# A change to a kernel

A Trainium2 kernel in raw Bass. Each change is traced through the code before it is run; then its result is given, and at the end why.

## The inputs

From the reference program:

~~~python
kernel_name = 'mk_decoder_postln_d4_seqx_r8_2b7f1e'
~~~

The reference program's inputs, by name, type and shape:

~~~text
x: float32 [8, 56, 256]
ctx_512: float32 [8, 1500, 64]
L0_attn_Wq: float32 [256, 2048]
L0_attn_Wk: float32 [256, 1024]
L0_attn_Wv: float32 [256, 1024]
L0_attn_Wg: float32 [256, 8]
L0_attn_Wc: float32 [2048, 256]
L0_attn_bc: float32 [256]
L0_xattn_Wq: float32 [2048, 256]
L0_xattn_w_kc_q: float32 [16, 128, 192]
L0_xattn_w_kc_kv: float32 [16, 128, 64]
L0_xattn_W_qr: float32 [16, 192, 64]
L0_xattn_W_kr: float32 [16, 64, 64]
L0_xattn_Wo: float32 [256, 2048]
L0_ffn_w_router: float32 [256, 128]
L0_ffn_w_gate: float32 [256, 1024]
L0_ffn_w_up: float32 [256, 1024]
L0_ffn_w_down: float32 [128, 256]
L0_ffn_amplitudes: float32 [128, 8, 2]
L0_ffn_expert_scale: float32 [128]
L0_ffn_shared_w_gate: float32 [256, 256]
L0_ffn_shared_w_up: float32 [256, 256]
L0_ffn_shared_w_down: float32 [256, 256]
L1_attn_q_weight: float32 [256, 256]
L1_attn_k_weight: float32 [256, 256]
L1_attn_v_weight: float32 [256, 256]
L1_attn_o_weight: float32 [256, 256]
L1_attn_q_bias: float32 [256]
L1_attn_k_bias: float32 [256]
L1_attn_v_bias: float32 [256]
L1_attn_o_bias: float32 [256]
L1_xattn_Wq: float32 [256, 256]
L1_xattn_Wkv_expand: float32 [512, 64]
L1_xattn_Wout: float32 [256, 256]
L1_ffn_router_w: float32 [16, 256]
L1_ffn_router_bias: float32 [16]
L1_ffn_Wu: float32 [16, 256, 128]
L1_ffn_Wg: float32 [16, 256, 128]
L1_ffn_Wd: float32 [16, 128, 256]
L1_ffn_Su: float32 [1, 256, 256]
L1_ffn_Sg: float32 [1, 256, 256]
L1_ffn_Sd: float32 [1, 256, 256]
L2_attn_q_w: float32 [256, 256]
L2_attn_kv_w: float32 [128, 256]
L2_attn_c_w: float32 [256, 256]
L2_xattn_Wq: float32 [2048, 256]
L2_xattn_w_kc_q: float32 [16, 128, 192]
L2_xattn_w_kc_kv: float32 [16, 128, 64]
L2_xattn_W_qr: float32 [16, 192, 64]
L2_xattn_W_kr: float32 [16, 64, 64]
L2_xattn_Wo: float32 [256, 2048]
L2_ffn_gate_w: float32 [8, 256]
L2_ffn_w_gate: float32 [8, 128, 256]
L2_ffn_w_up: float32 [8, 128, 256]
L2_ffn_w_down: float32 [8, 256, 128]
L2_ffn_sh_gate: float32 [256, 256]
L2_ffn_sh_up: float32 [256, 256]
L2_ffn_sh_down: float32 [256, 256]
L2_ffn_se_gate_w: float32 [1, 256]
L3_attn_norm_w: float32 [256]
L3_attn_wq: float32 [2048, 256]
L3_attn_wk: float32 [2048, 256]
L3_attn_wv: float32 [2048, 256]
L3_attn_wo: float32 [256, 2048]
L3_attn_qA: float32 [16, 256]
L3_attn_qB: float32 [2048, 16]
L3_attn_kA: float32 [16, 256]
L3_attn_kB: float32 [2048, 16]
L3_attn_vA: float32 [16, 256]
L3_attn_vB: float32 [2048, 16]
L3_attn_oA: float32 [16, 2048]
L3_attn_oB: float32 [256, 16]
L3_xattn_Wq: float32 [2048, 256]
L3_xattn_w_kc_q: float32 [16, 128, 192]
L3_xattn_w_kc_kv: float32 [16, 128, 64]
L3_xattn_W_qr: float32 [16, 192, 64]
L3_xattn_W_kr: float32 [16, 64, 64]
L3_xattn_Wo: float32 [256, 2048]
L3_ffn_router_w: float32 [8, 256]
L3_ffn_wg: float32 [8, 256, 176]
L3_ffn_wu: float32 [8, 256, 176]
L3_ffn_wd: float32 [8, 176, 256]
L3_ffn_sg: float32 [256, 352]
L3_ffn_su: float32 [256, 352]
L3_ffn_sd: float32 [352, 256]
~~~

## The kernel

This version passes the check below. Parts that the changes do not touch are left out, as marked.

~~~python
import concourse.bass as bass
from concourse import mybir
from contextlib import ExitStack
F32 = mybir.dt.float32
ALU = mybir.AluOpType
ACT = mybir.ActivationFunctionType
AX = mybir.AxisListType
B, T, D = 8, 56, 256
TP = 64
NT = B * T
J = B // 2
KT = D // 128
L, LC, LT = 1500, 64, 12
# ... lines 14 to 17 left out
        self.handle = handle
        self.base = 0
        self.n = 0
    def next(self):
        self.n += 1
        return self.handle, 1
    def at(self, k):
        return self.base + k
    def last(self):
        return self.base + self.n
class Core:
# ... lines 29 to 48 left out
    def at(self, off, n, parts=128):
        assert off + n <= ARENA, (off, n)
        return self.arena[0:parts, off:off + n]
# ... lines 52 to 79 left out
def norm_vector(c, s, dve, last):
# ... lines 81 to 93 left out
    for j in range(J):
        c.nc.vector.tensor_scalar(c.x_tok[:, j, :], c.x_tok[:, j, :], c.mv[:, j, 0:1], c.rstd[:, j:j + 1],
                                       ALU.subtract, ALU.mult).then_inc(*s.x_normed.next())
# ... lines 97 to 118 left out
def norm_store(c, s, sp, out):
    rows = out.rearrange("(j h) t d -> h t j d", h=2)
    sp.wait_ge(s.x_normed.handle, s.x_normed.at(J))
    stored = s.sem("stored")
    for h in range(2):
        sp.dma_start(rows[h], c.x_tok[h * TP:h * TP + T, :, :]).then_inc(stored.handle, 16)
# ... lines 125 to 142 left out
def l0_attention(c, prefetch):
# ... lines 144 to 201 left out
    with nc.Block(no_gpsimd_drain=True) as block:
# ... lines 203 to 209 left out
        def _(pool):
# ... lines 211 to 218 left out
            for g in range(GH):
# ... lines 220 to 222 left out
                for h in range(2):
                    nc.gpsimd.tensor_tensor(diag[g % 2][:, h], c.ident[0:2 * T, 0:2 * T].unsqueeze(1).broadcast_to([2 * T, J, 2 * T]),
                                            rsum[:, :, h].unsqueeze(2).broadcast_to([2 * T, J, 2 * T]), ALU.mult).then_inc(*diag_in.next())
        @block.tensor
        def _(pe):
# ... lines 228 to 233 left out
            for n, (kind, i) in enumerate(banks):
# ... lines 235 to 238 left out
                if kind == "context":
# ... lines 240 to 244 left out
                    continue
# ... lines 246 to 354 left out
        def _(dve):
# ... lines 356 to 362 left out
            nc.vector.scalar_tensor_tensor(out=lg2, in0=lg3, scalar=-2.0, in1=lg, op0=ALU.mult, op1=ALU.add).then_inc(*lg_in.next())
# ... lines 364 to 370 left out
            nc.vector.tensor_tensor(masked, lg.rearrange("p j g -> p g j").unsqueeze(3).broadcast_to([128, GH, J, T]),
                                         tri.rearrange("p (a b t) -> p a b t", a=1, b=1).broadcast_to([128, GH, J, T]),
                                         ALU.mult).then_inc(*masked_in.next())
            dve.wait_ge(masked_in.handle, masked_in.last())
            for n in range(0, NB, 2):
                dve.wait_ge(projected.handle, projected.at(n + 1))
                nc.vector.tensor_copy(*copy_out(n)).then_inc(*out_dve.next())
                if n in ROTATE_AT:
# ... lines 379 to 385 left out
                    for lo, hi in ((0, LC // 2), (LC // 2, 0)):
                        nc.vector.tensor_tensor(flipped[:, :, :, lo:lo + LC // 2], x[:, :, :, hi:hi + LC // 2],
                                                sn[:, :, :, lo:lo + LC // 2], ALU.mult).then_inc(*s.dve_chain.next())
                    dve.wait_ge(s.dve_chain.handle, s.dve_chain.last())
                    nc.vector.tensor_tensor(x, x, co, ALU.mult).then_inc(*s.dve_chain.next())
# ... lines 391 to 397 left out
            nc.vector.tensor_tensor(g3, g3, causal.unsqueeze(1).broadcast_to([128, GH * J, T]), ALU.mult).then_inc(*s.dve_chain.next())
            dve.wait_ge(s.dve_chain.handle, s.dve_chain.last())
            g4 = gate.rearrange("p (g j o t) -> p g j o t", g=GH, j=J, o=1)
            def weights(g):
# ... lines 402 to 404 left out
                nc.vector.tensor_tensor(a[g % 2].rearrange("p (j r t) -> p j r t", j=J, r=2),
                                             square[g % 2].rearrange("p (j r t) -> p j r t", j=J, r=2),
                                             g4[:, g].broadcast_to([128, J, 2, T]), ALU.mult).then_inc(*a_in.next())
# ... lines 408 to 415 left out
            def divide(g):
                dve.wait_ge(weighed.handle, weighed.at(g + 1))
                if g >= 2:
                    dve.wait_ge(projected_y.handle, projected_y.at(g - 1))
                for h in range(2):
                    dve.wait_ge(rn_in.handle, rn_in.at(2 * g + h + 1))
                    nc.vector.tensor_tensor(
                        yT[g % 2].rearrange("p r (j h) t -> p h j r t", h=2)[:, h, :, :, 0:T],
                        c.ps[:, 2 + h, 0:NT].rearrange("p (j r t) -> p j r t", j=J, r=2),
                        rnorm[:, h].rearrange("p (j r t) -> p j r t", j=J, r=2), ALU.mult).then_inc(*y_in.next())
            dve.wait_ge(padded.handle, padded.at(4))
            weights(0)
            for g in range(GH + 1):
                if g < GH:
                    invert(g)
                if g >= 1:
                    divide(g - 1)
                if g + 1 < GH:
                    weights(g + 1)
            norm_vector(c, s, dve, False)
NH, DQ, DH = 16, 192, 96
UNITS = NH * T // 128
def X_WEIGHTS(c, o, tag):
    if "rope" in o:
        q = {"kcq": (tag + "_kcq", c.at(o["kcq"], 3072)), "rope": ("q_rope", c.at(o["rope"], 4 * T, DH))}
    else:
        q = {"kcq": (tag + "_kcqT", c.at(o["kcq"], 4096, DH))}
    return {**q, "Wq": (tag + "_Wq", c.at(o["Wq"], 4096)),
            "Wqr": (tag + "_Wqr", c.at(o["Wqr"], 3072, 64)), "Wkr": (tag + "_Wkr", c.at(o["Wkr"], 1024, 64)),
            "kckv": (tag + "_kckv", c.at(o["kckv"], 1024)), "Wo": (tag + "_Wo", c.at(o["Wo"], 4096))}
X_AT = {"Wqr": 0, "Wkr": 3072, "Wq": 4096, "kcq": 8192, "kckv": 11264, "Wo": 12288, "QZ": 16384, "CT": 19968,
        "C": 23616, "Z": 25664, "buf": 27712, "rope": 36000, "PT": 0, "P": 6144, "RB": 12288}
X3_AT = {"Wq": 4096, "kcq": 8192, "Wqr": 24100, "Wkr": 36424, "kckv": 0, "Wo": 12288, "QZ": 16384, "CT": 19968,
         "C": 27648, "Z": 1024, "buf": 29696, "PT": 0, "P": 6144, "RB": 12288}
HALF = NH * T // 2
SPLIT = UNITS // 2
def cross_attention(c, name, o, rope, now, prefetch):
    nc, s = c.nc, Stage(c, name)
    if rope:
        wq = c.at(o["Wq"], 4096).rearrange("p (k h m) -> p k h m", k=KT, h=NH)
        kcq = c.at(o["kcq"], 3072).rearrange("p (h q) -> p h q", h=NH)
        tab = c.at(o["rope"], 4 * T, DH).rearrange("p (i t) -> p i t", i=4)
    else:
        wqT = c.at(o["Wq"], 4096).rearrange("p (h n) -> p h n", h=NH)
        kcqT = c.at(o["kcq"], 4096, DH).rearrange("p (e h m) -> p e h m", e=2, h=NH)
    wqr = c.at(o["Wqr"], 3072, 64).rearrange("p (h q) -> p h q", h=NH)
    wkr = c.at(o["Wkr"], 1024, 64).rearrange("p (h d) -> p h d", h=NH)
    kckv = c.at(o["kckv"], 1024).rearrange("p (h d) -> p h d", h=NH)
    wo = c.at(o["Wo"], 4096).rearrange("p (h n) -> p h n", h=NH)
    q2 = c.at(o["QZ"], J * NH * T).rearrange("p (j h t) -> p j h t", j=J, h=NH)
    cm = c.at(o["C"], 2048).rearrange("p (h n) -> p h n", h=8)
    z = c.at(o["Z"], 2048, DH).rearrange("p (h e d) -> p h e d", h=NH, e=2)
    buf = o["buf"]
    qhk = [c.at(buf + i * NT, NT) for i in range(2)]
    prod = [[c.at(buf + (2 + 4 * n + i) * NT, NT, DH) for i in range(4)] for n in range(2)]
    rot = [[c.at(buf + (10 + 2 * n + i) * NT, NT, DH) for i in range(2)] for n in range(4)]
    kz = [c.at(buf + 256 * i, 256).rearrange("p (h d) -> p h d", h=4) for i in range(2)]
    fold = [c.at(buf + 512 + 512 * i, 512).rearrange("p (k h d) -> p k h d", k=KT, h=4) for i in range(2)]
    ctxT = c.at(o["CT"], B * (HALF + TP - T)).rearrange("p (b q) -> p b q", b=B)
    pT = [c.at(o["PT"] + i * LT * 256, LT * 256, LP).rearrange("p (l e q) -> p l e q", l=LT, e=2) for i in range(2)]
    probs = [[c.at(o["P"] + (2 * i + e) * L, L) for e in range(2)] for i in range(2)]
    held = [c.at(o["RB"] + 128 * i, 128) for i in range(2)]
    low, total, inv = (c.sb_small[:, 8 * n:8 * n + 8].rearrange("p (i e) -> p i e", e=2) for n in range(3))
    peak = c.sb_small[:, 24:48].rearrange("p (i e k) -> p i e k", e=2, k=3)
    both = c.ps[:, 0:6, :].rearrange("p (k e) n -> p e k n", e=2)
    wide_mm, wide_in = s.sem("wide_mm"), s.sem("wide_in")
    kz_mm, kz_in, fold_mm, fold_in = s.sem("kz_mm"), s.sem("kz_in"), s.sem("fold_mm"), s.sem("fold_in")
    hk_mm, hk_in, big_mm, prod_in, rot_in, lat_mm, lat_in = (
        s.sem(x) for x in ("hk_mm", "hk_in", "big_mm", "prod_in", "rot_in", "lat_mm", "lat_in"))
    scored = [s.sem("scored_%d" % k) for k in range(3)]
    exped, recip, normed = ([s.sem(x + "_%d" % e) for e in range(2)] for x in ("exped", "recip", "normed"))
    maxed, lowered, turned_a, turned_b, a_in, b_in, late_in, pv_mm, kept, ct_in, ct_last = (
        s.sem(x) for x in ("maxed", "lowered", "turned_a", "turned_b", "a_in", "b_in", "late_in", "pv_mm", "kept", "ct_in", "ct_last"))
    padded = s.sem("padded")
    NU = J * UNITS
    steps = ([("Z", 0), ("Z", 1), ("C", 0), ("Z", 2), ("C", 1), ("Z", 3), ("C", 2), ("C", 3)] if rope else
             [("Z", 0), ("Z", 1), ("Z", 2), ("Z", 3), ("C", 0), ("C", 1), ("C", 2), ("C", 3)])
    def z_step(h):
        return steps.index(("Z", h // 4)) + 1
    def turn_bank(i, e, k):
        return 6 + (7 * i + 4 * e + k) % 2
    def weigh_bank(i):
        return 6 + (7 * (i + 1) + (3 if i + 1 < NU else 0)) % 2
    def parts(u):
        if u == SPLIT:
            return [(0, 0, 0, 64), (1, 1, 0, 64), (0, 1, 64, 128), (1, 0, 64, 128)]
        return [(0, 0, 0, 128), (1, 1, 0, 128)] if u < SPLIT else [(1, 0, 0, 128), (0, 1, 0, 128)]
    def placed(i):
        return 2 * (i + 1) + 2 * ((i + UNITS - SPLIT) // UNITS)
    with nc.Block(no_gpsimd_drain=True) as block:
        @block.sync
        def _(sp):
            for group, items in now:
                c.load(sp, group, items)
            sp.wait_ge(wide_in.handle, wide_in.at(8))
            sp.wait_ge(lat_in.handle, lat_in.at(4 * NH // 2))
# ... lines 512 to 517 stand in the diff
                    if h >= 4:
                        pool.wait_ge(lat_mm.handle, lat_mm.at((h - 2) // 2))
                    for e in range(2):
                        pool.wait_ge(prod_in.handle, prod_in.at(4 * h + 3 + e))
# ... lines 522 to 533 stand in the diff
            def arrived(group):
                pe.wait_ge(c.loaded[name + group].handle, 16 * c.expect[name + group])
            arrived("_first")
            def wide(n):
                kind, g = steps[n]
                if n >= 2:
                    pe.wait_ge(wide_in.handle, wide_in.at(n - 1))
                if kind == "Z":
                    for h in range(4 * g, 4 * g + 4):
                        for e in range(2):
                            m = nc.tensor.matmul(c.ps[0:DH, n % 2, ((h % 4) * 2 + e) * 64:((h % 4) * 2 + e + 1) * 64],
                                                 wqr[:, h, e * DH:(e + 1) * DH], wkr[:, h, :], start=True, stop=True)
                else:
                    for i in range(2):
                        for e in range(2):
                            h = 2 * g + i + 8 * e
                            m = nc.tensor.matmul(c.ps[e * 64:(e + 1) * 64, n % 2, i * D:(i + 1) * D], kckv[:, h, :],
                                                 wo[:, h, :], start=True, stop=True)
                m.then_inc(*wide_mm.next())
            def first(h):
                if h >= 2:
                    pe.wait_ge(hk_in.handle, hk_in.at(h - 1))
                for k in range(KT):
                    m = nc.tensor.matmul(c.ps[:, 2 + h % 2, 0:NT], wq[:, k, h, :], c.x_feat[:, k, :, 0:T],
                                         start=(k == 0), stop=(k == KT - 1))
                m.then_inc(*hk_mm.next())
            def second(h):
                pe.wait_ge(hk_in.handle, hk_in.at(h + 1))
                for e in range(2):
                    if h > 0:
                        pe.wait_ge(prod_in.handle, prod_in.at(4 * (h - 1) + 2 * (e + 1)))
                    m = nc.tensor.matmul(c.ps[0:DH, 4 + e, 0:NT], kcq[:, h, e * DH:(e + 1) * DH], qhk[h % 2],
                                         start=True, stop=True)
                    m.then_inc(*big_mm.next())
            def third(p):
                pe.wait_ge(rot_in.handle, rot_in.at(4 * p + 4))
                pe.wait_ge(wide_in.handle, wide_in.at(z_step(2 * p)))
                if p >= 2:
                    pe.wait_ge(lat_in.handle, lat_in.at(4 * (p - 1)))
                for e in range(2):
                    for r in range(2):
                        h = 2 * p + r
                        m = nc.tensor.matmul(c.ps[r * 64:(r + 1) * 64, 6 + p % 2, 0:NT], z[:, h, e, :], rot[h % 4][e],
                                             start=(e == 0), stop=(e == 1), skip_group_check=True)
                m.then_inc(*lat_mm.next())
            def fold_kz(g):
                pe.wait_ge(wide_in.handle, wide_in.at(z_step(4 * g)))
                if g >= 2:
                    pe.wait_ge(kz_in.handle, kz_in.at(g - 1))
                for h in range(4 * g, 4 * g + 4):
                    for e in range(2):
                        m = nc.tensor.matmul(c.ps[:, 2 + g % 2, (h % 4) * 64:(h % 4 + 1) * 64], kcqT[:, e, h, :],
                                             z[:, h, e, :], start=(e == 0), stop=(e == 1))
                m.then_inc(*kz_mm.next())
            def fold_wq(g):
                pe.wait_ge(kz_in.handle, kz_in.at(g + 1))
                if g >= 2:
                    pe.wait_ge(fold_in.handle, fold_in.at(g - 1))
                for k in range(KT):
                    for h in range(4 * g, 4 * g + 4):
                        at = k * 256 + (h % 4) * 64
                        m = nc.tensor.matmul(c.ps[:, 4 + g % 2, at:at + 64], wqT[:, h, k * 128:(k + 1) * 128],
                                             kz[g % 2][:, h % 4, :], start=True, stop=True)
                m.then_inc(*fold_mm.next())
            def folded(p):
                pe.wait_ge(fold_in.handle, fold_in.at(p // 2 + 1))
                if p >= 2:
                    pe.wait_ge(lat_in.handle, lat_in.at(4 * (p - 1)))
                for k in range(KT):
                    m = nc.tensor.matmul(c.ps[:, 6 + p % 2, 0:NT], fold[p // 2 % 2][:, k, 2 * (p % 2):2 * (p % 2) + 2, :],
                                         c.x_feat[:, k, :, 0:T], start=(k == 0), stop=(k == KT - 1))
                m.then_inc(*lat_mm.next())
            def score(i, k):
                if i > 0 and k == 0:
                    for e in range(2):
                        pe.wait_ge(exped[e].handle, exped[e].at(i))
                j, u = i // UNITS, i % UNITS
                q = q2[:, j, :, :].rearrange("p h t -> p (h t)")[:, u * 128:(u + 1) * 128]
                for e in range(2):
                    nc.tensor.matmul(both[:, e, k, 0:4 * LP], q[e * 64:(e + 1) * 64],
# ... lines 614 to 655 left out
            def turn(i, e, k):
                if k == 0:
                    pe.wait_ge(normed[e].handle, normed[e].at(i + 1))
# ... lines 659 to 664 left out
                if e == 1 and k == 1 and i > 0:
                    pe.wait_ge(kept.handle, kept.at(i))
                if e == 1 and k == 2:
                    pe.wait_ge(b_in.handle, b_in.at(i + 1))
                for l in range(4):
                    m = nc.tensor.transpose(c.ps[0:LP, turn_bank(i, e, k), l * 128:(l + 1) * 128],
                                            probs[i % 2][e][:, (4 * k + l) * LP:(4 * k + l + 1) * LP], c.ident[:])
                m.then_inc(*(turned_b if e else turned_a).next())
            def weigh(i):
                j, u = i // UNITS, i % UNITS
                if i + 1 < NU:
# ... lines 676 to 679 left out
                for l in range(LT):
                    for r, e, lo, hi in parts(u):
                        m = nc.tensor.matmul(y[r * 64:(r + 1) * 64, lo:hi], c.ctx_pos[:, j, l, e, :],
                                             pT[i % 2][:, l, e, lo:hi], start=(l == 0 and lo == 0),
                                             stop=(l == LT - 1), skip_group_check=True)
                m.then_inc(*pv_mm.next())
            def project(j):
                for e in range(2):
                    pe.wait_ge(exped[e].handle, exped[e].at(NU))
                pe.wait_ge(ct_in.handle, ct_in.at(placed(min(UNITS * (j + 1), NU - 1) - 1)))
# ... lines 690 to 692 left out
                for h in range(8):
                    for e in range(2):
                        m = nc.tensor.matmul(c.ps[e * 64:(e + 1) * 64, j // 2, (j % 2) * D:(j % 2 + 1) * D],
                                             ctxT[:, 2 * j + e, h * T:h * T + TP], cm[:, h, :],
# ... lines 697 to 699 left out
            for i in range(1, NU):
# ... lines 701 to 710 left out
            for k in range(3):
                turn(NU - 1, 0, k)
            project(0)
            weigh(NU - 2)
            project(1)
            for k in range(3):
                turn(NU - 1, 1, k)
            project(2)
            weigh(NU - 1)
# ... lines 720 to 722 left out
        def _(act):
            nc.scalar.activation(c.warm[:], c.eps[:], ACT.Exp).then_inc(*s.act_chain.next())
            def place(p):
                act.wait_ge(lat_mm.handle, lat_mm.at(p + 1))
                for r in range(2):
                    for e in range(2):
                        nc.scalar.copy(q2[e * 64:(e + 1) * 64, :, (2 * p + r + 8 * e) % NH, :],
                                       valid(c.ps[r * 64:(r + 1) * 64, 6 + p % 2, 0:NT])[:, e::2, :]).then_inc(*lat_in.next())
            if rope:
                for h in range(NH + 2):
                    if h < NH:
                        act.wait_ge(hk_mm.handle, hk_mm.at(h + 1))
                        if h >= 2:
                            act.wait_ge(big_mm.handle, big_mm.at(2 * (h - 1)))
                        nc.scalar.copy(qhk[h % 2], c.ps[:, 2 + h % 2, 0:NT]).then_inc(*hk_in.next())
                    if h % 2 == 1 and h >= 3:
                        place(h // 2 - 1)
            else:
                for t in range(6):
                    if t < 4:
                        act.wait_ge(kz_mm.handle, kz_mm.at(t + 1))
                        if t >= 2:
                            act.wait_ge(fold_mm.handle, fold_mm.at(t - 1))
                        nc.scalar.copy(kz[t % 2].rearrange("p h d -> p (h d)"), c.ps[:, 2 + t % 2, 0:256]).then_inc(*kz_in.next())
                    if t >= 2:
                        place(2 * (t - 2))
                        place(2 * (t - 2) + 1)
            def exp(i, e):
                act.wait_ge(lowered.handle, lowered.at(i + 1))
                if i == 0:
                    act.wait_ge(wide_in.handle, wide_in.at(8))
                nc.scalar.activation(probs[i % 2][e].rearrange("p (k l) -> p k l", k=3), both[:, e, :, 0:4 * LP],
                                     ACT.Exp, bias=low[:, i % 4, e:e + 1],
                                     accum_out=total[:, i % 4, e:e + 1]).then_inc(*exped[e].next())
            def copy_turned(i, e, k):
                done = turned_b if e else turned_a
                act.wait_ge(done.handle, done.at(3 * i + k + 1))
                nc.scalar.copy(pT[i % 2][:, 4 * k:4 * k + 4, e, :],
                               c.ps[0:LP, turn_bank(i, e, k), :].rearrange("p (l q) -> p l q", l=4)).then_inc(
                                   *(late_in if e else a_in).next())
            for i in range(NU + 1):
                if i >= 1:
                    for k in range(3):
                        copy_turned(i - 1, 0, k)
                if i < NU:
                    exp(i, 0)
                    exp(i, 1)
                if i >= 1:
                    copy_turned(i - 1, 1, 1)
                    copy_turned(i - 1, 1, 2)
            norm_scalar(c, s, act, False)
        @block.vector
        def _(dve):
            def wide_out(n):
                dve.wait_ge(wide_mm.handle, wide_mm.at(n + 1))
                kind, g = steps[n]
                if kind == "Z":
                    nc.vector.tensor_copy(z[:, 4 * g:4 * g + 4, :, :].rearrange("p h e d -> p (h e d)"),
                                          c.ps[0:DH, n % 2, :]).then_inc(*wide_in.next())
                else:
                    nc.vector.tensor_copy(cm[:, 2 * g:2 * g + 2, :].rearrange("p h n -> p (h n)"),
                                          c.ps[:, n % 2, :]).then_inc(*wide_in.next())
            if rope:
                wide_out(0)
                for h in range(NH):
                    if h % 2 == 0 and h < 14:
                        wide_out(h // 2 + 1)
                    if h >= 2:
                        dve.wait_ge(rot_in.handle, rot_in.at(2 * (h - 1)))
                    for e, f in ((0, 0), (1, 1), (0, 1), (1, 0)):
                        src = e if f == 0 else 1 - e
                        dve.wait_ge(big_mm.handle, big_mm.at(2 * h + 1 + src))
                        nc.vector.tensor_tensor(valid(prod[h % 2][2 * e + f]), valid(c.ps[0:DH, 4 + src, 0:NT]),
                                                tab[:, 2 * e + f, :].unsqueeze(1).broadcast_to([DH, B, T]),
                                                ALU.mult).then_inc(*prod_in.next())
            else:
                for t in range(8):
                    wide_out(t)
                    if 2 <= t <= 5:
                        g = t - 2
                        dve.wait_ge(fold_mm.handle, fold_mm.at(g + 1))
                        if g >= 2:
                            dve.wait_ge(lat_mm.handle, lat_mm.at(2 * (g - 1)))
                        nc.vector.tensor_copy(fold[g % 2].rearrange("p k h d -> p (k h d)"), c.ps[:, 4 + g % 2, :]).then_inc(*fold_in.next())
            def rowmax(i, k):
                dve.wait_ge(scored[k].handle, scored[k].at(2 * (i + 1)))
                nc.vector.tensor_reduce(peak[:, i % 4, :, k], both[:, :, k, 0:4 * LP], AX.X,
                                        ALU.max).then_inc(*maxed.next())
            def lower(i):
                dve.wait_ge(maxed.handle, maxed.at(3 * (i + 1)))
                nc.vector.tensor_reduce(low[:, i % 4, :], peak[:, i % 4, :, :], AX.X, ALU.max,
                                        negate=True).then_inc(*lowered.next())
# ... lines 815 to 824 stand in the diff
                                      c.ps[0:LP, turn_bank(i, 1, 0), :].rearrange("p (l q) -> p l q", l=4)).then_inc(*b_in.next())
            def keep(i):
                dve.wait_ge(pv_mm.handle, pv_mm.at(i + 1))
                if i >= 2:
                    dve.wait_ge(ct_in.handle, ct_in.at(placed(i - 2)))
                nc.vector.tensor_copy(held[i % 2], c.ps[:, weigh_bank(i), 0:128]).then_inc(*kept.next())
            def keep_last(i):
                j, u = i // UNITS, i % UNITS
                dve.wait_ge(pv_mm.handle, pv_mm.at(i + 1))
                for r, e, lo, hi in parts(u):
                    rows, at = slice(r * 64, (r + 1) * 64), 128 * u - HALF * (r ^ e)
                    nc.vector.tensor_copy(ctxT[rows, 2 * j + e, at + lo:at + hi],
                                          c.ps[rows, weigh_bank(i), lo:hi]).then_inc(*ct_last.next())
            for i in range(NU + 1):
# ... lines 839 to 845 stand in the diff
                    lower(i)
                if i >= 2:
                    keep(i - 2)
                if i >= 1:
                    copy_turned(i - 1)
            keep_last(NU - 1)
            dve.wait_ge(ct_last.handle, ct_last.last())
            norm_vector(c, s, dve, False)
class Experts:
    def __init__(self, cols, experts, top, chunks, gate_tiles, gate, up, down, downs, router, spread, extra):
        self.cols, self.experts, self.top, self.chunks = cols, experts, top, chunks
        self.hidden, self.gate, self.up, self.down, self.downs = gate_tiles, gate, up, down, downs
        self.router, self.spread, self.extra = router, spread, extra
def feed_forward(c, name, f, now, prefetch, store=None, meanwhile=None):
    nc, s = c.nc, Stage(c, name)
    kind, E, last = name[:2], f.experts, store is not None
    wg = c.at(f.gate, KT * f.hidden).rearrange("p (k n) -> p k n", k=KT)
    wu = c.at(f.up, KT * f.hidden).rearrange("p (k n) -> p k n", k=KT)
    wd = c.at(f.down, f.downs * D).rearrange("p (h n) -> p h n", n=D)
    wr = c.at(f.router, KT * f.cols).rearrange("p (k n) -> p k n", k=KT)
    W = 16384
    hid = [c.at(W + 512 * i, 512).rearrange("p (b t) -> p b t", b=B) for i in range(2)]
    silu = [c.at(W + 1024 + NT * i, NT) for i in range(2)]
    comb = c.at(W + 1920, 512).rearrange("p (j e) -> p j e", j=J)
    combT = c.at(W + 2432, NT)
    cand = c.at(W + 2880, J * (E + 8)).rearrange("p (j e) -> p j e", j=J)
    left = c.at(W + 3424, J * (E + 8)).rearrange("p (j e) -> p j e", j=J)
    ex = c.at(W + 3968, J * E).rearrange("p (j e) -> p j e", j=J)
    top8 = c.at(W + 4480, J * 8).rearrange("p (j e) -> p j e", j=J)
    small = c.at(W + 4512, 32)
    mix = c.at(W + 4544, 32)
    spread = c.at(f.spread, 2048).rearrange("p (h m) -> p h m", m=128)[:, 0:16, :]
    logits, expin, exped, comb_in, comb_t, combT_in = (
        s.sem(x) for x in ("logits", "expin", "exped", "comb_in", "comb_t", "combT_in"))
    gu_mm, bc_mm, silu_in, hid_in, down_mm, padded = (
        s.sem(x) for x in ("gu_mm", "bc_mm", "silu_in", "hid_in", "down_mm", "padded"))
    N = len(f.chunks)
    weighted = [n for n, ch in enumerate(f.chunks) if ch[2] is not None]
    mixing = kind == "L0"
    def bank(n):
        return 2 + 3 * (n % 2)
    with nc.Block(no_gpsimd_drain=True) as block:
        @block.sync
        def _(sp):
            if now:
                c.load(sp, name + "_late", now)
            prefetch(sp)
            if last:
                norm_store(c, s, sp, store)
        @block.gpsimd
        def _(pool):
            for i in range(2):
                nc.gpsimd.memset(hid[i][:, :, T:TP], 0.0).then_inc(*padded.next())
            nc.gpsimd.memset(comb, 0.0).then_inc(*padded.next())
            nc.gpsimd.memset(cand[:, :, E:E + 8], -3.0e38).then_inc(*padded.next())
            nc.gpsimd.memset(top8, -3.0e38).then_inc(*padded.next())
            pool.wait_ge(padded.handle, padded.at(5))
        @block.tensor
        def _(pe):
            pe.wait_ge(c.loaded[name].handle, 16 * c.expect[name])
            for j in range(J):
                for k in range(KT):
                    m = nc.tensor.matmul(c.ps[:, 7, j * f.cols:(j + 1) * f.cols], c.x_feat[:, k, 2 * j:2 * j + 2, :],
                                         wr[:, k, :], start=(k == 0), stop=(k == KT - 1))
            m.then_inc(*logits.next())
            def arrived_late():
                if now:
                    pe.wait_ge(c.loaded[name + "_late"].handle, 16 * c.expect[name + "_late"])
            def gate_up(n):
                if n - 1 > 0:
                    pe.wait_ge(hid_in.handle, hid_in.at(n - 1))
                m_ = f.chunks[n][0]
                for i, w in enumerate((wg, wu)):
                    for k in range(KT):
                        m = nc.tensor.matmul(c.ps[0:m_, bank(n) + i, 0:NT], w[:, k, n * 128:n * 128 + m_],
                                             c.x_feat[:, k, :, 0:T], start=(k == 0), stop=(k == KT - 1))
                m.then_inc(*gu_mm.next())
            def weights(n):
                if n in weighted:
                    pe.wait_ge(combT_in.handle, combT_in.at(1))
# ... lines 926 to 978 left out
        def _(dve):
# ... lines 980 to 983 left out
            if mixing:
                amp = c.at(f.extra, 16)
                scale = c.at(f.extra + 16, 1)
                V.tensor_tensor(amp, amp, amp, ALU.mult).then_inc(*s.dve_chain.next())
# ... lines 988 to 996 left out
                V.tensor_scalar(mix[:, 0:8], mix[:, 0:8], mix[:, 8:9], scale, ALU.mult, ALU.mult).then_inc(*s.dve_chain.next())
# ... lines 998 to 1000 left out
            def gated(n):
# ... lines 1002 to 1008 left out
                if n in weighted:
                    V.tensor_tensor(sl, up, sl, ALU.mult).then_inc(*s.dve_chain.next())
                    dve.wait_ge(s.dve_chain.handle, s.dve_chain.last())
                    dve.wait_ge(bc_mm.handle, bc_mm.at(weighted.index(n) + 1))
                    V.tensor_tensor(h, valid(c.ps[0:m_, bank(n) + 2, 0:NT]), valid(sl), ALU.mult).then_inc(*hid_in.next())
                else:
                    V.tensor_tensor(h, valid(up), valid(sl), ALU.mult).then_inc(*hid_in.next())
# ... lines 1016 to 1031 left out
            if mixing:
# ... lines 1033 to 1036 left out
                V.tensor_tensor(ex, ex, spr(small[:, 4:8]), ALU.mult).then_inc(*s.dve_chain.next())
# ... lines 1038 to 1051 left out
            V.tensor_tensor(ex, ex, left[:, :, 0:E], ALU.mult).then_inc(*s.dve_chain.next())
# ... lines 1053 to 1067 left out
            V.tensor_tensor(comb[:, :, 0:E], ex, spr(small[:, 12:16]), ALU.mult).then_inc(*comb_in.next())
# ... lines 1069 to 1076 left out
class SmallHeads:
    def __init__(self, c, s, base, hd, scale, mask, v_at=None):
# ... lines 1079 to 1092 left out
        self.ctxT = c.at(o + 7168, 1024).rearrange("p (k b t) -> p k b t", k=KT, b=B)
# ... lines 1094 to 1164 left out
    def vector(self, dve):
# ... lines 1166 to 1193 left out
        for j in range(J):
            for k in range(KT):
# ... lines 1196 to 1198 left out
                V.tensor_tensor(o, src.rearrange("p (i m d) -> p i m d", i=4, m=self.nm),
                                     r.broadcast_to([128, 4, self.nm, self.hd]), ALU.mult).then_inc(*self.ctx_in.next())
    def scalar(self, act):
# ... lines 1202 to 1212 left out
        for k in range(KT):
            act.wait_ge(self.ctx_t.handle, self.ctx_t.at(k + 1))
            A.copy(self.ctxT[:, k, :, :], c.ps[:, 6 + k, :].rearrange("p (b t) -> p b t", b=B)).then_inc(*self.ctxT_in.next())
# ... lines 1216 to 1227 left out
def quantise(c, s, dve, tm_in, tmax_in, src, res, cb, small, cb_in, done):
# ... lines 1229 to 1233 left out
    mx, mn, cmax, t1, thr, fac, sc, inv = (f(i) for i in range(8))
# ... lines 1235 to 1242 left out
    V.tensor_scalar(cb, cb, 0.5, None, ALU.mult).then_inc(*cb_in.next())
# ... lines 1244 to 1261 left out
    for m in range(7):
        V.scalar_tensor_tensor(out=thr, in0=t1, scalar=2.0 ** (m - 7), in1=cmax, op0=ALU.mult, op1=ALU.is_lt).then_inc(*s.dve_chain.next())
        dve.wait_ge(s.dve_chain.handle, s.dve_chain.last())
        V.scalar_tensor_tensor(out=fac, in0=thr, scalar=1.0, in1=fac, op0=ALU.add, op1=ALU.mult).then_inc(*s.dve_chain.next())
        dve.wait_ge(s.dve_chain.handle, s.dve_chain.last())
    V.tensor_tensor(sc, t1, fac, ALU.mult).then_inc(*s.dve_chain.next())
    dve.wait_ge(s.dve_chain.handle, s.dve_chain.last())
    V.tensor_scalar(sc, sc, 1.0 / 7.0, 1e-9, ALU.mult, ALU.max).then_inc(*s.dve_chain.next())
    dve.wait_ge(s.dve_chain.handle, s.dve_chain.last())
    V.reciprocal(inv, sc).then_inc(*s.dve_chain.next())
    dve.wait_ge(s.dve_chain.handle, s.dve_chain.last())
    V.tensor_tensor(r3, r3, spread(inv), ALU.mult).then_inc(*s.dve_chain.next())
# ... lines 1274 to 1278 left out
    V.tensor_tensor(r3, r3, spread(sc), ALU.mult).then_inc(*done.next())
    dve.wait_ge(done.handle, done.last())
WQ4_AT = 24908
def quantise_weights(c, s, dve, step):
# ... lines 1283 to 1289 left out
    elif step == 1:
        V.tensor_scalar(wsc[:, 0:8], wsc[:, 0:8], 1.0 / 7.0, 1e-9, ALU.mult, ALU.max).then_inc(*s.dve_chain.next())
        dve.wait_ge(s.dve_chain.handle, s.dve_chain.last())
        V.reciprocal(wsc[:, 8:16], wsc[:, 0:8]).then_inc(*s.dve_chain.next())
    elif step == 2:
        V.tensor_tensor(wq4, w, wsc[:, 8:16].unsqueeze(2).broadcast_to([128, 8, D]), ALU.mult).then_inc(*s.dve_chain.next())
# ... lines 1296 to 1299 left out
    elif step == 5:
        V.tensor_tensor(wq4, wq4, wsc[:, 0:8].unsqueeze(2).broadcast_to([128, 8, D]), ALU.mult).then_inc(*s.dve_chain.next())
    dve.wait_ge(s.dve_chain.handle, s.dve_chain.last())
def l1_attention(c, now, prefetch):
# ... lines 1304 to 1318 left out
    at = SmallHeads(c, s, W, 8, 8 ** -0.5, None)
# ... lines 1320 to 1329 left out
    with nc.Block(no_gpsimd_drain=True) as block:
# ... lines 1331 to 1424 left out
        def _(dve):
# ... lines 1426 to 1434 left out
            for k in range(KT):
                dve.wait_ge(proj.handle, proj.at(k + 1))
                for m in range(at.nm):
                    V.tensor_scalar(at.k[:, m, k, :, 0:T], valid(c.ps[:, 2 + k, 0:NT]), bias[:, 2 + k:3 + k],
                                         c.heads8[:, m:m + 1], ALU.add, ALU.mult).then_inc(*at.k_in.next())
            at.vector(dve)
            for k in range(KT):
                dve.wait_ge(at.ctxT_in.handle, at.ctxT_in.at(k + 1))
                V.tensor_copy(valid(src[:, k * NT:(k + 1) * NT]), at.ctxT[:, k, :, 0:T]).then_inc(*s.dve_chain.next())
# ... lines 1444 to 1451 left out
def output_of(c, s, at, pe, wo):
    pe.wait_ge(at.ctxT_in.handle, at.ctxT_in.at(KT))
    for k in range(KT):
        for j in range(J):
            m = project_out(c, pe, j, k, at.ctxT[:, k, 2 * j:2 * j + 2, :], wo[:, k, :], k == 0, k == KT - 1)
# ... lines 1457 to 1465 left out
    at = SmallHeads(c, s, 15360, 16, 0.25, mask, 0)
# ... lines 1467 to 1519 left out
def l2_attention(c, now, prefetch):
# ... lines 1521 to 1525 left out
    at = SmallHeads(c, s, 16384, 16, 0.25, mask)
# ... lines 1527 to 1529 left out
    with nc.Block(no_gpsimd_drain=True) as block:
# ... lines 1531 to 1570 left out
        def _(dve):
            V = nc.vector
            dve.wait_ge(c.loaded["L2_attn"].handle, 16 * c.expect["L2_attn"])
            for n in range(4):
                dve.wait_ge(proj.handle, proj.at(2 * n + 2))
                for i in range(2):
                    V.tensor_tensor(valid(prod[i]), valid(c.ps[:, 2 * n + i, 0:NT]),
                                         tab[:, i, :].unsqueeze(1).broadcast_to([128, B, T]), ALU.mult).then_inc(*s.dve_chain.next())
# ... lines 1579 to 1593 left out
def l3_attention(c, now, prefetch):
# ... lines 1595 to 1631 left out
    with nc.Block(no_gpsimd_drain=True) as block:
# ... lines 1633 to 1641 left out
        def _(pool):
# ... lines 1643 to 1647 left out
            for n in range(2 * NH):
# ... lines 1649 to 1651 left out
                nc.gpsimd.tensor_tensor(valid(b), valid(b), tab[:, 1, :].unsqueeze(1).broadcast_to([128, B, T]),
                                        ALU.mult).then_inc(*turned_in.next())
# ... lines 1654 to 1660 left out
        def _(pe):
            pe.wait_ge(c.loaded["L3_attn"].handle, 16 * c.expect["L3_attn"])
            def lora(n):
                i, r, at = lora_step(n)
                rows = slice(32 * i, 32 * i + 32)
                bank = c.ps[:, at, :]
                if i < 3:
                    m = nc.tensor.matmul(bank, Am[rows, i, (r // 4) * 128:(r // 4 + 1) * 128],
                                         Bm[rows, (r % 4) * 512:(r % 4 + 1) * 512], start=True, stop=True)
                else:
                    for e in range(2):
                        m = nc.tensor.matmul(bank[:, e * D:(e + 1) * D],
                                             Bm[rows, (2 * r + e) * 128:(2 * r + e + 1) * 128], oB[rows], start=True, stop=True)
# ... lines 1674 to 1759 left out
        def _(act):
# ... lines 1761 to 1772 left out
            def swap(h, i):
# ... lines 1774 to 1777 left out
                for e in range(2):
                    lo, hi = e * 64, (1 - e) * 64
                    nc.scalar.copy(prod[2 * i + 1][lo:lo + 64], c.ps[hi:hi + 64, 2 + i, 0:NT]).then_inc(*swapped.next())
# ... lines 1781 to 1804 left out
        def _(dve):
            V = nc.vector
            for j in range(J):
                V.tensor_tensor(hx[:, j, :], c.x_tok[:, j, :], c.x_tok[:, j, :], ALU.mult).then_inc(*squared.next())
# ... lines 1809 to 1812 left out
            V.tensor_scalar(small[:, 4:8], small[:, 0:4], 1.0 / D, 1e-6, ALU.mult, ALU.add).then_inc(*ms_in.next())
# ... lines 1814 to 1817 left out
            for j in range(J):
                V.tensor_scalar(hx[:, j, :], c.x_tok[:, j, :], small[:, 8 + j:9 + j], None, ALU.mult).then_inc(*h_in.next())
            def fold(n):
                dve.wait_ge(lora_mm.handle, lora_mm.at(n + 1))
                t = lora_target(n)
                V.scalar_tensor_tensor(out=t, in0=c.ps[:, lora_step(n)[2], :], scalar=1.0 / 16, in1=t,
                                       op0=ALU.mult, op1=ALU.add).then_inc(*lora_in.next())
            dve.wait_ge(c.loaded["L3_attn"].handle, 16 * c.expect["L3_attn"])
            for n in range(NL):
                if n == NV:
                    dve.wait_ge(h_in.handle, h_in.last())
                    V.tensor_scalar(c.x_tok[:], c.x_tok[:], 2.0, None, ALU.mult).then_inc(*s.dve_chain.next())
# ... lines 1830 to 1833 left out
            def rotate(n):
# ... lines 1835 to 1838 left out
                V.tensor_tensor(valid(prod[2 * i]), valid(c.ps[:, 2 + i, 0:NT]),
                                tab[:, 0, :].unsqueeze(1).broadcast_to([128, B, T]), ALU.mult).then_inc(*prod_in.next())
# ... lines 1841 to 1851 left out
            def divide(h):
                dve.wait_ge(exped.handle, exped.at(h + 1))
                r = p[h % 2][:, :, 0:T]
                V.tensor_reduce(small[:, 20:24], r, AX.X, ALU.add).then_inc(*s.dve_chain.next())
                dve.wait_ge(s.dve_chain.handle, s.dve_chain.last())
                V.reciprocal(small[:, 24:28], small[:, 20:24]).then_inc(*s.dve_chain.next())
                dve.wait_ge(s.dve_chain.handle, s.dve_chain.last())
                V.tensor_tensor(r, r, small[:, 24:28].unsqueeze(2).broadcast_to([128, J, T]), ALU.mult).then_inc(*p_in.next())
            for h in range(NH + 1):
# ... lines 1861 to 1863 left out
                if h >= 1:
                    shift(h - 1)
                    divide(h - 1)
# ... lines 1867 to 1891 left out
def decoder_program(nc, dram, out):
    with ExitStack() as ctx:
        c = Core(nc, ctx, dram)
        c.sb_small = ctx.enter_context(nc.sbuf_tensor("softmax_stats", [128, 48], F32))
# ... lines 1896 to 1944 left out
def lay_out(i, np):
# ... lines 1946 to 1950 left out
    def rows(w, n=128):
# ... lines 1952 to 1965 left out
    def rope(length, dim):
        inv = np.float32(1.0) / (np.float32(10000.0) ** (np.arange(0, dim, 2, dtype=np.float32) / np.float32(dim)))
        a = np.arange(length, dtype=np.float32)[:, None] * inv.astype(np.float32)[None, :]
# ... lines 1969 to 1977 left out
    out["L0a_bc"] = rows(f("L0_attn_bc"))
# ... lines 1979 to 1999 left out
    cat = lambda parts: tiles(np.concatenate(parts, axis=1))
# ... lines 2001 to 2010 left out
    out["L1f_bias"] = rows(f("L1_ffn_router_bias"))
# ... lines 2012 to 2031 left out
    out["L1a_ob"] = rows(f("L1_attn_o_bias"))
# ... lines 2033 to 2077 left out
~~~

## The check

Each version is built for the chip and then run in the instruction-level simulator with its race detector on. The run must end, and the outputs must be finite and agree with the reference within bounds. A version can fail by a data race, a semaphore race, a deadlock, NaN or inf, wrong values, a read of memory that it has not written, or a refusal by the build. The simulator fills memory that was never written with NaN and refuses most reads of bytes that still belong to an earlier tile.

## Change 1, to the kernel above

~~~diff
--- before.py
+++ after.py
@@ -512,6 +512,12 @@
             prefetch(sp)
         @block.gpsimd
         def _(pool):
+            def place(i):
+                j, u = i // UNITS, i % UNITS
+                pool.wait_ge(kept.handle, kept.at(i + 1))
+                for r, e, lo, hi in parts(u):
+                    rows, at = slice(r * 64, (r + 1) * 64), 128 * u - HALF * (r ^ e)
+                    nc.gpsimd.tensor_copy(ctxT[rows, 2 * j + e, at + lo:at + hi], held[i % 2][rows, lo:hi]).then_inc(*ct_in.next())
             nc.gpsimd.memset(ctxT[:, :, HALF:HALF + TP - T], 0.0).then_inc(*padded.next())
             if rope:
                 for h in range(NH):
@@ -522,12 +528,16 @@
                         nc.gpsimd.tensor_tensor(rot[h % 4][e], prod[h % 2][2 * e], prod[h % 2][2 * e + 1],
                                                 ALU.add).then_inc(*rot_in.next())
             pool.wait_ge(padded.handle, padded.at(1))
-            for i in range(NU - 1):
-                j, u = i // UNITS, i % UNITS
-                pool.wait_ge(kept.handle, kept.at(i + 1))
-                for r, e, lo, hi in parts(u):
-                    rows, at = slice(r * 64, (r + 1) * 64), 128 * u - HALF * (r ^ e)
-                    nc.gpsimd.tensor_copy(ctxT[rows, 2 * j + e, at + lo:at + hi], held[i % 2][rows, lo:hi]).then_inc(*ct_in.next())
+            for i in range(NU):
+                for e in range(2):
+                    pool.wait_ge(recip[e].handle, recip[e].at(i + 1))
+                    nc.gpsimd.tensor_scalar(probs[i % 2][e], probs[i % 2][e], inv[:, i % 4, e:e + 1], None,
+                                            ALU.mult).then_inc(*normed[e].next())
+                for e in range(2):
+                    pool.wait_ge(normed[e].handle, normed[e].at(i + 1))
+                if i > 0:
+                    place(i - 1)
+                    pool.wait_ge(ct_in.handle, ct_in.last())
             pool.wait_ge(ct_in.handle, ct_in.last())
         @block.tensor
         def _(pe):
@@ -815,10 +825,6 @@
             def invert(i, e):
                 dve.wait_ge(exped[e].handle, exped[e].at(i + 1))
                 nc.vector.reciprocal(inv[:, i % 4, e:e + 1], total[:, i % 4, e:e + 1]).then_inc(*recip[e].next())
-            def divide(i, e):
-                dve.wait_ge(recip[e].handle, recip[e].at(i + 1))
-                nc.vector.tensor_scalar(probs[i % 2][e], probs[i % 2][e], inv[:, i % 4, e:e + 1], None,
-                                        ALU.mult).then_inc(*normed[e].next())
             def copy_turned(i):
                 dve.wait_ge(turned_b.handle, turned_b.at(3 * i + 1))
                 nc.vector.tensor_copy(pT[i % 2][:, 0:4, 1, :],
@@ -839,7 +845,6 @@
                 if i >= 1:
                     for e in range(2):
                         invert(i - 1, e)
-                        divide(i - 1, e)
                 if i < NU:
                     for k in range(3):
                         rowmax(i, k)
~~~

### Trace

1. The diff, hunk by hunk.
 - Hunk 1 defines a Pool-side `place(i)`: wait on `kept`, then copies from `held[i % 2]` to `ctxT`, counted on `ct_in`.
 - Hunk 2 replaces the loop over `range(NU - 1)` with one over `range(NU)`: wait on `recip`, scale `probs[i % 2][e]` in place by `inv`, count on `normed`, wait on `normed`, then `place(i - 1)` and a wait on `ct_in`.
 - Hunk 3 deletes the DVE `divide`, including its wait on `recip`.
 - Hunk 4 deletes the call, leaving `invert(i - 1, e)`.
 - No buffer, bank or shape is new.

2. Constants. NH = 16, T = 56, so UNITS = 16*56/128 = 7, J = 4, NU = 28, SPLIT = 3. The old loop placed units 0 to 26. The new one places i - 1 for i = 1..27, again 0 to 26. Unit 27 stays with `keep_last`. `placed(3)` = 2*4 + 2*((3+4)//7) = 10; units 0 to 2 give 6 increments and unit 3 gives 4, total 10. `placed(26)` = 54 + 2*(30//7) = 62; 27 units at 2 plus 2 extra for each of the four split units (3, 10, 17, 24) is 62. The counts stand.

3. Operand legality. `nc.gpsimd.tensor_scalar(probs[i % 2][e], ..., inv[:, i % 4, e:e + 1], None, ALU.mult)` has a [128, 1500] fp32 SBUF input and output and a [128, 1] fp32 scalar in `sb_small`. The Trainium skill's GPSIMD page forbids PSUM to this engine; nothing here is in PSUM. Each Q7 core reads and writes its own partitions, for `probs`, `inv`, `held[rows]` and `ctxT[rows]` alike, so neither the in-place scale nor the copies need bytes another core wrote in the preceding Pool instruction. `place` is local to `pool`; ACT's `place(p)` is a different function in another body.

4. Does Pool read finished `probs` and `inv`? `invert` waits `exped[e].at(i + 1)`, then its reciprocal increments `recip[e]`. Pool waits `recip[e].at(i + 1)`. For i = 0 that is 1; for i = 13, 14; for i = 27, 28, produced by DVE iteration 28, where `i >= 1` holds. The exp write reaches Pool through DVE's wait and the completion increment. Both inputs are ordered.

5. Does PE read `probs` after the scale? `turn` at k == 0 waits `normed[e].at(i + 1)`, and `normed[e]` now has Pool as its sole incrementer, one per unit and side. The value rises 1..28 in Pool order. Each wait has one increment that meets it.

6. Can exp overwrite `probs[i % 2]` while Pool scales it? The next write is `exp(i + 2, e)`. ACT runs `copy_turned(i, 1, 2)` in its iteration i + 1, with `done.at(3 * i + k + 1)` = 3i + 3 on `turned_b`, and `copy_turned(i, 0, 2)` on `turned_a` before it. Those come from transposes that waited `normed`. So exp(2) follows both scales and all reads of unit 0; exp(27) follows unit 25. The deleted DVE order is not needed for this.

7. The small slots, with i % 4. `invert(4)` rewrites slot 0 of `inv`, read by Pool's scale of unit 0. `invert(4)` waits `exped` at 5; exp(4) comes after ACT saw unit 0's transposes, hence after `normed` 1. `total` slot 0 is rewritten by exp(4), read by `invert(0)`: `recip` 1 was awaited by Pool, whose `normed` led to PE and then ACT. `low` slot 0 is rewritten by `lower(4)`, read by exp(0); `invert(0)` waited `exped` 1 earlier on DVE. The removed `recip` wait leaves none of these open.

8. Can Pool's new single order deadlock? Pool iteration i: scale i, then `place(i - 1)`, which needs `kept` = i, i.e. `keep(i - 1)` in DVE iteration i + 1.
 - In that DVE iteration `invert(i)` is first, so scale i is released before `keep(i - 1)` blocks on `pv_mm.at(i)`.
 - `weigh(i - 1)` must not need scale i + 1. The printed tail shows `turn(27, 0, k)`, `project(0)`, `weigh(26)`, then `turn(27, 1, k)`: `weigh(i - 1)` follows only unit i's transposes. Scale i precedes `place(i - 1)`, so that agrees.
 - Reaching scale i requires Pool to finish `place(i - 2)`, which needs `keep(i - 2)` from DVE iteration i, already past.
 The PE steady loop and some waits of `weigh` are left out; the printed tail is the pattern relied on.

9. Trips through that order.
 - First: scale 0 after DVE iteration 1's `invert(0)`; no place; scale 1 after iteration 2's `invert(1)`, then `place(0)` after `keep(0)` in the same iteration.
 - Middle, i = 13: `keep(12)` in DVE iteration 14 waits `placed(10)`; Pool did `place(10)` in its iteration 11, whose `keep(10)` ran in DVE iteration 12.
 - Last: DVE iteration 28 does `invert(27)`, then `keep(26)`. Pool scales 27, PE does `turn(27, 0)`, then `weigh(26)`, `keep(26)` completes, `place(26)` follows. `turn(27, 1, 1)` waits `kept` 27, met by the same `keep(26)`.
 Nothing waits in a circle.

10. `project` waits. `project(0)` waits `placed(6)`, `project(1)` `placed(13)`, `project(2)` `placed(20)`: all done in Pool iterations 7, 14 and 21, well before scale 27. For j = 3 the formula gives `placed(26)`, met after `weigh(26)` and `keep(26)`, both earlier than `weigh(27)`. `project(0)` sits before `weigh(26)` but needs none of it.

11. `held` and `ctxT` reuse. `keep(i)` waits `placed(i - 2)` before overwriting `held[i % 2]`, and `place` waits `kept`. `keep_last(27)` writes u = 6 columns, while `place(26)` writes u = 5 columns: disjoint. `padded` is awaited once before the loop. `ct_in.last()` follows the increments issued so far on Pool, a reachable value.

12. Values. The scale multiplies the same fp32 data by the same reciprocal before the same transposes; only the engine changes.

13. Weighing. The riskiest new access is Pool's in-place write of `probs` against `exp(i + 2)`; ACT's `act.wait_ge(done.handle, done.at(3 * i + k + 1))` closes it. The riskiest new order, scale before place, agrees with DVE's `invert` before `keep`. The residual doubt is the unseen PE loop. The forecast is a pass.

Verdict before the run: it passes the check (chance of passing: 90 in 100).

### Result

The version passed the check. It also gave the right result on a Trainium2 chip.

## Why change 1 passed

A near version failed with a data race:

~~~text
RaceCondition: Serialization hazard (Pool instruction with Q7 core 4 reading SBUF partitions 64-79 then Pool instruction with Q7 core 0 reading SBUF partitions 64-79): the earlier instruction is Pool instruction #63 and engine Pool is only synchronized with Pool instructions through #62 when the current instruction issues; two Q7 cores both reading, or both writing, the same 16 SBUF partitions at the same time can corrupt data and hang the Pool engine (seen on trn2 hardware). Make the Pool engine wait for the earlier instruction's completion before it issues the current one.
Earlier instruction:
[cut]
~~~

From that version to this one:

~~~diff
--- before.py
+++ after.py
@@ -534,7 +534,9 @@
                     nc.gpsimd.tensor_scalar(probs[i % 2][e], probs[i % 2][e], inv[:, i % 4, e:e + 1], None,
                                             ALU.mult).then_inc(*normed[e].next())
-                if i == 0:
-                    continue
-                place(i - 1)
+                for e in range(2):
+                    pool.wait_ge(normed[e].handle, normed[e].at(i + 1))
+                if i > 0:
+                    place(i - 1)
+                    pool.wait_ge(ct_in.handle, ct_in.last())
             pool.wait_ge(ct_in.handle, ct_in.last())
         @block.tensor
~~~

The most fragile place is the alternation on Pool between the full-height scale of `probs[i % 2][e]` and the copies in `place`, which have `rows = slice(r * 64, (r + 1) * 64)`. By the settled rule, Q7 cores are counted from the operand's start partition. The scale starts at 0, so core 4 serves partitions 64-79. The `r = 1` copy starts at 64, so core 0 serves them.

The near version's message names exactly those two cores on those partitions, both reading. The earlier instruction, #63, is likely the `e = 1` scale and the later one the `held` copy in `place`. Pool was synchronized only through #62.

The added `pool.wait_ge(normed[e].handle, normed[e].at(i + 1))`, for both sides, makes Pool wait for the scales before `place(i - 1)`. The wait `pool.wait_ge(ct_in.handle, ct_in.last())` inside the loop covers the opposite turn, from the copies to the next scale. The near run reports only the first turn.

The Trainium skill's GPSIMD page says consecutive Pool instructions are not a barrier between cores; the message extends this to two reads. Within one `place`, the two halves occupy disjoint partitions, and parts of the same half share a start, so they keep the same core map.

The trace in hindsight. The forecast was right, but the main Pool hazard was closed by a wrong cause.

Step 3 is false: "Each Q7 core reads and writes its own partitions, for `probs`, `inv`, `held[rows]` and `ctxT[rows]` alike". For the rows from 64, core 0 serves 64-79, while the scale gives those to core 4. The waits on `normed` and `ct_in` are what keep them apart. Step 1 lists both waits, yet no step asks why they are there, and step 13 names a different access as the riskiest.

Steps 2 and 4 to 12 recount correctly, including `placed(26)` = 62. Step 8's order of `weigh` rests on the printed tail, with the steady PE loop left out. The passing simulator run settles that doubt for the simulator; the chip's right result is separate evidence.

To carry over. When work moved to Pool alternates operands starting at partition 0 with operands starting at 64, map the cores from each start and check that Pool waits for completion at both turns, reads against reads included.
